# A change to a kernel

A Trainium2 kernel in raw Bass for eight cores. Each change is traced through the code before it is run; then its result is given, and at the end why.

## The inputs

The reference program's inputs, by name, type and shape, before any split over the cores:

~~~text
L0_attn_x: float32 [8, 2048, 1024]
L0_attn_Wq: float32 [1024, 1024]
L0_attn_Wk: float32 [1024, 1024]
L0_attn_Wv: float32 [1024, 1024]
L0_attn_Wo: float32 [1024, 1024]
L0_attn_gamma: float32 [1024]
L0_attn_beta: float32 [1024]
L0_attn_Wg1: float32 [1024, 64]
L0_attn_Wg2: float32 [64, 1024]
L0_ffn_W: float32 [1024, 1024]
L0_ffn_b: float32 [1024]
L0_ffn_lora_down: float32 [4, 100]
L0_ffn_lora_up: float32 [50, 4]
L0_ffn_down_aux: float32 [100, 1024]
L0_ffn_up_aux: float32 [1024, 50]
~~~

## The kernel

This version passes the check below. Parts that the changes do not touch are left out, as marked.

~~~python
import numpy as np
import ml_dtypes
import concourse.bass as bass
import concourse.mybir as mybir
from concourse.bass_utils import run_bass_kernel_spmd
F32 = mybir.dt.float32
BF16 = mybir.dt.bfloat16
I32 = mybir.dt.int32
AF = mybir.ActivationFunctionType
ALU = mybir.AluOpType
T = 2048
E = 1024
H = 16
DH = 64
CH = 128
NCH = T // CH
NPAIR = H // 2
NTILE = T // 128
TB = 256
NB = T // TB
EPS = 1e-5
NRING = 8
WQ, WK, WV, WF, WO = range(5)
BF = np.dtype(ml_dtypes.bfloat16)
def A(ten, row0, col0, dims, rowcount=None):
    stride = ten.shape[1]
    if rowcount is None:
        rowcount = ten.shape[0] - row0
    return bass.AP(ten, row0 * stride + col0, [[stride, rowcount]] + list(dims))
def _build_slopes(n):
    def po2(m):
        start = 2.0 ** (-(2.0 ** (-(np.log2(m) - 3))))
        return [start * start ** i for i in range(m)]
    if np.log2(n).is_integer():
        return po2(n)
    closest = 2 ** int(np.floor(np.log2(n)))
    return po2(closest) + _build_slopes(2 * closest)[0::2][: n - closest]
# ... lines 38 to 65 left out
        lamcb=lamcb.astype(BF), identb=np.eye(128, dtype=BF))
def block_steps(b, fill):
    g, h, t = 2 * b, 2 * b + 1, 2 * b + 4
    at = {i: [] for i in range(-1, 20)}
    after_o = max(fill.index(("O", b - 1, 3)), 7)
    after_f = fill.index(("F", b, 3))
    at[-1] += [("t1", b), ("s", g, 0)]
    at[0] += [("s", g, 1), ("kt", g)]
    if b == 1:
        at[1] += [("nt", 1)]
        at[3] += [("gd", b, 0)]
        at[4] += [("gd", b, 1)]
    else:
        at[1] += [("gd", b, 0)]
        at[3] += [("gd", b, 1)]
    at[2] += [("qkv", g), ("sv", g), ("kvm", g), ("ost", g), ("kvd", g + 1)]
    if b == 1:
        at[2] += [("y", 1)]
    at[4] += [("qh", h)]
    at[5] += [("no", g)]
    at[after_o] += [("nt", g), ("s", h, 0)]
    at[after_o + 1] += [("s", h, 1), ("kt", h), ("y", g)]
    at[after_o + 2] += [("qkv", h), ("sv", h), ("kvm", h), ("ost", h), ("kvd", h + 1)]
    if t < NTILE:
        at[5] += [("xst", t)]
        at[6] += [("xn", t), ("xst", t + 1)]
        at[8] += [("xn", t + 1)]
        at[max(after_f + 1, 9)] += [("xt", t)]
        at[max(after_f + 2, 12)] += [("xt", t + 1)]
    last = max(after_o + 5, 13)
    at[last] += [("no", h), ("qh", g + 2)]
    at[last + 1] += [("nt", h)]
    at[last + 3] += [("y", h)]
    s = list(at[-1])
    for i, u in enumerate(fill):
        s.append(u)
        s += at[i]
    return s
def four(kind, b):
    return [(kind, b, u) for u in range(4)]
def make_steps():
    s = [("xst", 0), ("xst", 1), ("xn", 0), ("xt", 0), ("xst", 2), ("xn", 1), ("xt", 1), ("xst", 3),
         ("xn", 2), ("xn", 3)]
    s += [("st", WQ, 0, 0), ("st", WQ, 1, 0), ("xt", 2), ("st", WQ, 2, 0), ("st", WQ, 3, 0),
          ("xt", 3), ("st", WQ, 4, 0), ("st", WQ, 0, 1), ("st", WQ, 1, 1), ("st", WQ, 5, 0),
          ("st", WQ, 2, 1), ("st", WQ, 3, 1), ("st", WQ, 6, 0), ("st", WQ, 4, 1), ("st", WQ, 5, 1),
          ("st", WQ, 7, 0), ("st", WQ, 6, 1), ("st", WQ, 7, 1)]
    for w, b in ((WK, 0), (WK, 1), (WV, 0)):
        s += [("st", w, k, b) for k in range(8)]
    s += [("small",), ("lp", 0), ("lp", 1), ("t1", 0), ("qh", 0), ("kvd", 0), ("s", 0, 0),
          ("V", 1, 0), ("lm", 0), ("lm", 1), ("s", 0, 1), ("kt", 0), ("V", 1, 1), ("gd", 0, 0),
          ("qkv", 0), ("sv", 0), ("kvm", 0), ("ost", 0), ("kvd", 1), ("qh", 1), ("wf", 0, 0),
          ("wf", 0, 1), ("V", 1, 2), ("gd", 0, 1), ("wf", 1, 0), ("wf", 1, 1), ("V", 1, 3),
          ("s", 1, 0), ("no", 0), ("wf", 2, 0), ("wf", 2, 1), ("wf", 3, 0), ("wf", 3, 1), ("s", 1, 1),
          ("kt", 1), ("wf", 4, 0), ("wf", 4, 1), ("nt", 0), ("qkv", 1), ("sv", 1), ("kvm", 1),
          ("ost", 1), ("kvd", 2), ("qh", 2), ("wf", 5, 0), ("wf", 5, 1), ("y", 0), ("wf", 6, 0),
          ("wf", 6, 1), ("wf", 7, 0), ("wf", 7, 1), ("xst", 4), ("no", 1), ("xn", 4), ("F", 0, 0),
          ("xst", 5), ("F", 0, 1), ("xn", 5), ("F", 0, 2), ("F", 0, 3), ("xt", 4), ("xt", 5)]
    s += [("cast", WO, k) for k in range(8)]
    s += block_steps(1, four("Q", 2) + four("K", 2) + four("O", 0) + four("F", 1) + four("V", 2))
    for b in range(2, NB - 1):
        s += block_steps(b, four("O", b - 1) + four("F", b) + four("Q", b + 1) + four("K", b + 1)
                         + four("V", b + 1))
    b = NB - 1
    g, h = 2 * b, 2 * b + 1
    s += [("t1", b), ("s", g, 0), ("O", b - 1, 0), ("s", g, 1), ("kt", g), ("qkv", g), ("gd", b, 0),
          ("O", b - 1, 1), ("gd", b, 1), ("sv", g), ("kvm", g), ("qh", h), ("ost", g), ("s", h, 0),
          ("O", b - 1, 2), ("s", h, 1), ("O", b - 1, 3), ("no", g), ("F", b, 0), ("qkv", h),
          ("sv", h), ("ost", h), ("nt", g), ("F", b, 1), ("F", b, 2), ("y", g), ("no", h),
          ("F", b, 3), ("nt", h), ("OL", 0, 0), ("OL", 0, 1), ("y", h), ("OL", 1, 0), ("OL", 1, 1)]
    return s
def build():
    nc = bass.Bass("TRN2", target_bir_lowering=False)
    dx = nc.dram_tensor("x", [T, E], F32, kind="ExternalInput").ap()
    dxt = nc.dram_tensor("xt", [NB * 128, 2048], F32, kind="ExternalInput").ap()
    dws = [nc.dram_tensor(n, [E, E], F32, kind="ExternalInput").ap()
           for n in ("wq", "wk", "wv", "wt", "wo")]
    dwg1 = nc.dram_tensor("wg1", [128, 512], F32, kind="ExternalInput").ap()
    dwg2 = nc.dram_tensor("wg2", [128, 512], F32, kind="ExternalInput").ap()
    dcol = nc.dram_tensor("cols", [128, 24], F32, kind="ExternalInput").ap()
    dldown = nc.dram_tensor("ldownt", [100, 4], F32, kind="ExternalInput").ap()
    dlup = nc.dram_tensor("lupt", [4, 50], F32, kind="ExternalInput").ap()
    ddaux = nc.dram_tensor("daux", [100, E], F32, kind="ExternalInput").ap()
    duaux = nc.dram_tensor("uauxt", [50, E], F32, kind="ExternalInput").ap()
    dmaskt = nc.dram_tensor("maskt", [128, H * CH], BF16, kind="ExternalInput").ap()
    dlamqb = nc.dram_tensor("lamqb", [128, 1024], BF16, kind="ExternalInput").ap()
    dlamkb = nc.dram_tensor("lamkb", [128, 1024], BF16, kind="ExternalInput").ap()
    dlamcb = nc.dram_tensor("lamcb", [128, 512], BF16, kind="ExternalInput").ap()
    didb = nc.dram_tensor("identb", [128, 128], BF16, kind="ExternalInput").ap()
    dy = nc.dram_tensor("y", [NB * 128, 2048], F32, kind="ExternalOutput").ap()
    cur = 16768
    off = {}
    def mk(name, shape, dt, at=None):
        nonlocal cur
        size = shape[1] * (2 if dt == BF16 else 4)
        if at is None:
            cur = (cur + 63) // 64 * 64
            at = cur
            cur += size
        off[name] = at
        return nc.alloc_sbuf_tensor_at(name, shape, dt, offset=at)
    WS = [mk(n, [128, 8192], BF16) for n in ("WQ", "WK", "WV", "WF", "WO")]
    WG1 = mk("WG1", [128, 1024], BF16)
    WG2 = mk("WG2", [128, 512], BF16)
    RING = [mk(f"RING{i}", [128, 1024], F32) for i in range(NRING)]
    XN = [mk(f"XN{i}", [128, 1024], BF16) for i in range(2)]
    XNT = [mk(f"XNT{i}", [128, 2048], BF16) for i in range(2)]
    QT = [mk(f"QT{i}", [128, 2048], BF16) for i in range(2)]
    KT = [mk(f"KT{i}", [128, 2048], BF16) for i in range(2)]
    VO = [mk(f"VO{i}", [128, 2048], BF16) for i in range(2)]
    G = mk("G", [128, 2048], BF16)
    TH = mk("TH", [128, 2048], F32)
    UN = mk("UN", [128, 1024], BF16)
    YT = mk("YT", [128, 2048], BF16)
    SAB = mk("SAB", [128, 2048], BF16)
    QH = [mk(f"QH{i}", [128, 1024], BF16) for i in range(2)]
    KTM = mk("KTM", [128, 1024], BF16)
    KVS = [mk(f"KVS{i}", [128, 512], BF16) for i in range(2)]
    KVD = mk("KVD", [128, 512], BF16)
    ON = mk("ON", [128, 1024], BF16)
    SG = [mk(f"SG{i}", [128, 512], F32) for i in range(2)]
    MASKT = mk("MASKT", [128, 2048], BF16)
    LAMQB = mk("LAMQB", [128, 1024], BF16)
    LAMKB = mk("LAMKB", [128, 1024], BF16)
    LAMCB = mk("LAMCB", [128, 512], BF16)
    IDB = mk("IDB", [128, 128], BF16)
    T1 = mk("T1", [128, 256], BF16)
    COLS = mk("COLS", [128, 24], F32)
    HALF = mk("HALF", [128, 16], F32)
    BSX = [mk(f"BSX{i}", [128, 12], F32) for i in range(2)]
    BSO = [mk(f"BSO{i}", [128, 12], F32) for i in range(2)]
    MVX = [mk(f"MVX{i}", [128, 2], F32) for i in range(2)]
    RSX = [mk(f"RSX{i}", [128, 1], F32) for i in range(2)]
    MVO = [mk(f"MVO{i}", [128, 2], F32) for i in range(2)]
    RSO = [mk(f"RSO{i}", [128, 2], F32) for i in range(2)]
    VEX = [mk(f"VEX{i}", [128, 1], F32) for i in range(2)]
    VEO = [mk(f"VEO{i}", [128, 1], F32) for i in range(2)]
    EXPO = mk("EXPO", [128, 1], F32)
    LUPB = mk("LUPB", [4, 50], BF16)
    LDB = mk("LDB", [100, 4], BF16)
    LUPL = mk("LUPL", [4, 50], F32)
    LDL = mk("LDL", [100, 4], F32)
# ... lines 208 to 210 left out
    DAUXL = mk("DAUXL", [100, 1024], F32, at=off["SG0"])
    UAUXL = mk("UAUXL", [50, 1024], F32, at=off["TH"] + 4096)
    DAUXB = mk("DAUXB", [100, 1024], BF16, at=off["YT"])
    LPB = mk("LPB", [4, 1024], BF16, at=off["YT"] + 2048)
    UAUXB = mk("UAUXB", [50, 1024], BF16, at=off["G"])
    LMB = mk("LMB", [50, 1024], BF16, at=off["G"] + 2048)
    PR = [nc.alloc_psum_tensor(f"pr{i}", [128, 512], F32) for i in range(4)]
    PS = nc.alloc_psum_tensor("ps", [128, 1024], F32)
    PO = nc.alloc_psum_tensor("po", [128, 1024], F32)
    BANK = [PR[0][:], PR[1][:], PS[:, 0:512], PS[:, 512:1024],
            PR[2][:], PR[3][:], PO[:, 0:512], PO[:, 512:1024]]
    def sem(name):
        return nc.alloc_semaphore(name)
# ... lines 224 to 226 left out
    s_id = sem("ident_loaded")
# ... lines 228 to 244 left out
    s_u = sem("unit_summed")
    s_ua = sem("unit_stored_act")
    s_ud = sem("unit_stored_dve")
# ... lines 248 to 259 left out
    s_un = sem("o_affine")
    s_y = sem("y_ready")
    s_res = sem("residual_added")
    STEPS = make_steps()
    LOADS = [("x", t) for t in range(4)]
    LOADS += [("w", w, k) for w in (WQ, WK, WV, WF) for k in range(8)]
    LOADS += [("x", 4), ("x", 5)]
    LOADS += [("w", WO, k) for k in range(8)]
    for b in range(NB):
# ... lines 269 to 271 left out
    RPOS = {e: n for n, e in enumerate(LOADS)}
    def loaded(e):
        return s_ring[RPOS[e] % NRING], 16 * (RPOS[e] // NRING + 1)
    def slot(e):
        return RING[RPOS[e] % NRING]
    TURNS = []
    for st in STEPS:
        if st[0] in ("Q", "K", "V", "F", "O", "OL", "lp", "lm", "wf", "t1", "xt", "kt", "nt", "kvm"):
            TURNS.append(st)
        elif st[0] == "gd":
            TURNS += [st + (0,), st + (1,)]
    TURN = {u: n for n, u in enumerate(TURNS)}
    OTHER = {"xt": s_xte, "kt": s_ktm, "nt": s_un, "kvm": s_kv}
    SUM, EMPTIED = {}, {}
    na, nd, nu = 20, 0, 20
    for u in TURNS:
        if u[0] in OTHER:
            EMPTIED[u] = (OTHER[u[0]], u[1] + 1)
            continue
        nu += 1
        SUM[u] = nu
        if u[0] in ("O", "OL", "wf"):
            nd += 1
            EMPTIED[u] = (s_ud, nd)
        else:
            na += 1
            EMPTIED[u] = (s_ua, na)
    def bank(u):
        return PR[TURN[u] % 4]
    def bank16(u):
        return PR[TURN[u] % 4][:].bitcast(BF16)
    def summed(u):
        return s_u, SUM[u]
    def bank_free(u):
        n = TURN[u]
        return EMPTIED[TURNS[n - 4]] if n >= 8 else (s_ua, (17, 18, 13, 14)[n % 4])
    def stored(kind, b, u):
        if (kind in "QK" and b < 2) or (kind, b) == ("V", 0):
            return s_ua, 8 * "QKV".index(kind) + 4 * b + u + 1
        return EMPTIED[(kind, b, u)]
    CASTS = [(w, k) for w in (WQ, WK, WV, WO) for k in range(8)]
    def cast_done(w, k):
        return s_cast, CASTS.index((w, k)) + 1
    def sp_program(sp):
        sp.dma_start(out=IDB[:], in_=didb).then_inc(s_id, 16)
        def store(b, h):
            sp.wait_ge(s_res, 4 * b + 2 * h + 2)
            n = RPOS[("r", b, h)]
            sp.dma_start(out=dy[b * 128:(b + 1) * 128, h * 1024:(h + 1) * 1024],
                         in_=RING[n % NRING][:]).then_inc(s_out[n % NRING], 16)
        nout = [0] * NRING
        for n, e in enumerate(LOADS):
            i = n % NRING
            if n >= NRING:
                old = LOADS[n - NRING]
                if old[0] == "x":
                    sp.wait_ge(s_xn, old[1] + 1)
                elif old[0] == "r":
                    store(old[1], old[2])
                    nout[i] += 1
                    sp.wait_ge(s_out[i], 16 * nout[i])
                elif old[1] == WF:
                    sp.wait_ge(*EMPTIED[("wf", old[2], 1)])
                else:
                    sp.wait_ge(*cast_done(old[1], old[2]))
            if e[0] == "x":
                src = dx[e[1] * 128:(e[1] + 1) * 128, :]
            elif e[0] == "r":
                src = dxt[e[1] * 128:(e[1] + 1) * 128, e[2] * 1024:(e[2] + 1) * 1024]
            else:
                src = dws[e[1]][e[2] * 128:(e[2] + 1) * 128, :]
            sp.dma_start(out=RING[i][:], in_=src).then_inc(s_ring[i], 16)
            if e == ("w", WV, 7):
                for dst, src in ((WG1L, dwg1), (WG2L, dwg2), (COLS, dcol), (DAUXL, ddaux),
                                 (UAUXL, duaux), (LUPL, dlup), (LDL, dldown)):
                    sp.dma_start(out=dst[:], in_=src).then_inc(s_c, 16)
                for dst, src in ((MASKT, dmaskt), (LAMQB, dlamqb), (LAMKB, dlamkb), (LAMCB, dlamcb)):
                    sp.dma_start(out=dst[:], in_=src).then_inc(s_m, 16)
        for e in LOADS[-NRING:]:
            if e[0] == "r" and e[1] < NB - 1:
                store(e[1], e[2])
                nout[RPOS[e] % NRING] += 1
        b = NB - 1
        for c in range(2):
            for u in range(2):
                n = RPOS[("r", b, u)]
                sp.wait_ge(s_res, 4 * b + 2 * c + u + 1)
                sp.dma_start(
                    out=bass.AP(dy.tensor, b * 128 * 2048 + u * 1024 + c * 128,
                                [[2048, 128], [256, 4], [1, 128]]),
                    in_=A(RING[n % NRING], 0, c * 128, [[256, 4], [1, 128]])).then_inc(s_last, 16)
        for i in range(NRING):
            if nout[i]:
                sp.wait_ge(s_out[i], 16 * nout[i])
        sp.wait_ge(s_last, 64)
    def dve_program(dve):
        nst = 0
        def mean_var(lo, hi, bst, mv):
            nonlocal nst
            dve.bn_stats(out=bst[:, 0:6], in_=lo)
            dve.bn_stats(out=bst[:, 6:12], in_=hi).then_inc(s_bst, 1)
            nst += 1
            dve.wait_ge(s_bst, nst)
            return dve.bn_aggr(out=mv[:], in_=bst[:])
        for st in STEPS:
# ... lines 377 to 429 left out
            elif kind == "kvm":
# ... lines 431 to 433 left out
                dve.tensor_tensor(out=KVS[(g + 1) % 2][:], in0=KVD[:], in1=bank(st)[:],
                                  op=ALU.add).then_inc(s_kv, 1)
            elif kind == "y":
                g = st[1]
                b, c = g // 2, g % 2
                dve.wait_ge(s_un, g + 1)
                dve.wait_ge(*EMPTIED[("gd", b, 1, 1)])
                if b >= 1 and c == 0:
                    dve.wait_ge(*summed(("O", b - 1, 3)))
                dve.scalar_tensor_tensor(
                    out=A(YT, 0, c * 128, [[256, 8], [1, 128]]),
                    in0=A(TH, 0, c * 128, [[256, 8], [1, 128]]), scalar=1.0,
                    in1=A(UN, 0, 0, [[128, 8], [1, 128]]),
                    op0=ALU.add, op1=ALU.mult).then_inc(s_y, 1)
            elif kind == "O":
                b, u = st[1], st[2]
                n = 4 * b + u
                dve.wait_ge(*summed(st))
                dve.wait_ge(*stored("F", b, u))
                if n >= 2:
                    dve.wait_ge(s_res, n - 1)
                dve.tensor_tensor(out=SG[n % 2][:], in0=bank(st)[:],
                                  in1=G[:, u * 512:(u + 1) * 512],
                                  op=ALU.mult).then_inc(s_ud, 1)
            elif kind == "OL":
                c, u = st[1], st[2]
                n = 4 * (NB - 1) + 2 * c + u
                dve.wait_ge(*summed(st))
                dve.wait_ge(*stored("F", NB - 1, 2 * u + 1))
                dve.wait_ge(s_res, n - 1)
                dve.tensor_tensor(out=SG[n % 2][:], in0=bank(st)[:],
                                  in1=A(G, 0, u * 1024 + c * 128, [[256, 4], [1, 128]]),
                                  op=ALU.mult).then_inc(s_ud, 1)
    def act_program(act):
        for st in STEPS:
            kind = st[0]
            if kind == "xt":
                t = st[1]
                act.wait_ge(s_xt, t + 1)
                act.activation(out=A(XNT[t // 2 % 2], 0, t % 2 * 128, [[256, 8], [1, 128]]),
                               in_=bank16(st), func=AF.Copy).then_inc(s_xte, 1)
            elif kind == "st" and st[2] == 7:
                w, b = st[1], st[3]
                for u in range(4):
                    act.wait_ge(s_u, 8 * w + 4 * b + u + 1)
                    act.activation(out=(QT, KT, VO)[w][b][:, u * 512:(u + 1) * 512],
                                   in_=BANK[4 * b + u], func=AF.Silu).then_inc(s_ua, 1)
            elif kind == "lp":
                act.wait_ge(*summed(st))
                act.activation(out=LPB[0:4, st[1] * 512:(st[1] + 1) * 512],
                               in_=bank(st)[0:4, :], func=AF.Copy).then_inc(s_ua, 1)
            elif kind == "lm":
                act.wait_ge(*summed(st))
                act.activation(out=LMB[0:50, st[1] * 512:(st[1] + 1) * 512],
                               in_=bank(st)[0:50, :], func=AF.Copy).then_inc(s_ua, 1)
            elif kind == "t1":
                act.wait_ge(*summed(st))
                act.activation(out=T1[:], in_=bank(st)[:, 0:256],
                               func=AF.Copy).then_inc(s_ua, 1)
            elif kind == "gd":
# ... lines 494 to 496 left out
                if b >= 1 and d == 0:
                    act.wait_ge(s_y, 2 * b)
                for r in range(2):
                    act.wait_ge(*summed(st + (r,)))
                    act.activation(out=A(TH, 0, (4 * d + r) * 256, [[512, 2], [1, 256]]),
                                   in_=A(bank(st + (r,)), 0, 0, [[256, 2], [1, 256]]),
                                   func=AF.Tanh, scale=0.5).then_inc(s_ua, 1)
            elif kind in ("Q", "K"):
                b, u = st[1], st[2]
                act.wait_ge(*summed(st))
                if kind == "Q" and u == 0:
                    act.wait_ge(s_qh, 2 * b - 2)
                dst = QT if kind == "Q" else KT
                act.activation(out=dst[b % 2][:, u * 512:(u + 1) * 512],
                               in_=bank(st)[:], func=AF.Silu).then_inc(s_ua, 1)
            elif kind == "V":
                b, u = st[1], st[2]
                act.wait_ge(*summed(st))
                act.activation(out=VO[b % 2][:, u * 512:(u + 1) * 512],
                               in_=bank(st)[:], func=AF.Silu).then_inc(s_ua, 1)
            elif kind == "F":
                b, u = st[1], st[2]
                act.wait_ge(*summed(st))
                if b >= 1:
                    act.wait_ge(*EMPTIED[("O", b - 1, u)])
                if b == 0 and u == 0:
                    act.wait_ge(s_c, 7 * 16)
                for i in range(2):
                    oc = 2 * u + i
                    ins = act.activation(out=G[:, oc * 256:(oc + 1) * 256],
                                         in_=bank(st)[:, i * 256:(i + 1) * 256],
                                         func=AF.Silu, bias=COLS[:, oc:oc + 1])
                ins.then_inc(s_ua, 1)
            elif kind == "no":
                g = st[1]
# ... lines 532 to 537 left out
            elif kind == "nt":
# ... lines 539 to 542 left out
                if g >= 1:
                    act.wait_ge(s_y, g)
                for f in range(8):
                    ins = act.activation(out=UN[:, f * 128:(f + 1) * 128],
                                         in_=bank16(st)[:, f * 128:(f + 1) * 128],
                                         func=AF.Identity, bias=HALF[:, 8 + f:9 + f],
                                         scale=HALF[:, f:f + 1])
                ins.then_inc(s_un, 1)
    def pe_program(pe):
        def transposes(st, src):
            for f in range(8):
                mm = pe.matmul(bank16(st)[:, f * 128:(f + 1) * 128], src(f), IDB[:],
                               start=(f == 0), stop=(f == 7), is_transpose=True)
            return mm
        for st in STEPS:
# ... lines 558 to 578 left out
            elif kind == "st":
                w, k, b = st[1], st[2], st[3]
                pe.wait_ge(*cast_done(w, k))
                if k == 0 and w == WQ:
                    pe.wait_ge(s_xte, 2 * b + 2)
                for u in range(4):
                    if k == 0 and w != WQ:
                        pe.wait_ge(s_ua, 8 * (w - 1) + 4 * b + u + 1)
                    if w == WV:
                        c, n = u // 2, u % 2
                        mm = pe.matmul(BANK[4 * b + u],
                                       XNT[b][:, k * 256 + c * 128:k * 256 + (c + 1) * 128],
                                       WS[w][:, k * 1024 + n * 512:k * 1024 + (n + 1) * 512],
                                       start=(k == 0), stop=(k == 7))
                    else:
                        for j in range(2):
                            oc = 2 * u + j
                            mm = pe.matmul(BANK[4 * b + u][:, j * 256:(j + 1) * 256],
                                           WS[w][:, k * 1024 + oc * 128:k * 1024 + (oc + 1) * 128],
                                           XNT[b][:, k * 256:(k + 1) * 256],
                                           start=(k == 0 and j == 0), stop=(k == 7 and j == 1))
                    if k == 7:
                        mm.then_inc(s_u, 1)
            elif kind == "lp":
                h = st[1]
                pe.wait_ge(*bank_free(st))
                pe.wait_ge(s_sm, 7)
                pe.matmul(bank(st)[0:4, :], LDB[:], DAUXB[:, h * 512:(h + 1) * 512],
                          start=True, stop=True).then_inc(s_u, 1)
            elif kind == "lm":
                h = st[1]
# ... lines 610 to 645 left out
            elif kind in ("Q", "K", "F", "O"):
# ... lines 647 to 658 left out
                for j in range(2):
                    oc = 2 * u + j
                    for k in range(8):
                        mm = pe.matmul(bank(st)[:, j * 256:(j + 1) * 256],
                                       WS[w][:, k * 1024 + oc * 128:k * 1024 + (oc + 1) * 128],
                                       src[:, k * 256:(k + 1) * 256],
                                       start=(j == 0 and k == 0), stop=(j == 1 and k == 7))
                mm.then_inc(s_u, 1)
            elif kind == "V":
                b, u = st[1], st[2]
                c, n = u // 2, u % 2
                pe.wait_ge(*bank_free(st))
                for k in range(8):
                    mm = pe.matmul(bank(st)[:],
                                   XNT[b % 2][:, k * 256 + c * 128:k * 256 + (c + 1) * 128],
                                   WS[WV][:, k * 1024 + n * 512:k * 1024 + (n + 1) * 512],
                                   start=(k == 0), stop=(k == 7))
                mm.then_inc(s_u, 1)
            elif kind == "OL":
                c, u = st[1], st[2]
                pe.wait_ge(*bank_free(st))
                pe.wait_ge(s_y, 2 * (NB - 1) + c + 1)
                for j in range(4):
                    oc = 4 * u + j
                    for k in range(8):
                        mm = pe.matmul(bank(st)[:, j * 128:(j + 1) * 128],
                                       WS[WO][:, k * 1024 + oc * 128:k * 1024 + (oc + 1) * 128],
                                       YT[:, k * 256 + c * 128:k * 256 + (c + 1) * 128],
                                       start=(j == 0 and k == 0), stop=(j == 3 and k == 7))
                mm.then_inc(s_u, 1)
            elif kind == "s":
                g, w = st[1], st[2]
                b, c = g // 2, g % 2
                pe.wait_ge(*stored("Q", b, 2 * w + 1))
                pe.wait_ge(*stored("K", b, 2 * w + 1))
                if g == 0 and w == 0:
                    pe.wait_ge(s_ua, 20)
                else:
                    pe.wait_ge(s_mk, 2 * g + w)
                for i in range(4):
                    col = (4 * w + i) * 256 + c * 128
                    for r in range(2):
                        mm = pe.matmul(PS[:, r * 512 + i * 128:r * 512 + (i + 1) * 128],
                                       KT[b % 2][r * 64:(r + 1) * 64, col:col + 128],
                                       QT[b % 2][r * 64:(r + 1) * 64, col:col + 128],
                                       start=(i == 0), stop=(i == 3), tile_position=(64 * r, 0))
                mm.then_inc(s_s, 1)
            elif kind == "qkv":
                g = st[1]
                pe.wait_ge(s_qh, g + 1)
                if g == 0:
                    pe.wait_ge(s_kv0, 1)
                    pe.wait_ge(s_ua, 16)
                else:
                    pe.wait_ge(s_kv, g)
                    pe.wait_ge(s_no, g)
# ... lines 715 to 747 left out
    def pool_program(pool):
        def cast(w, k):
            pool.wait_ge(*loaded(("w", w, k)))
            pool.tensor_copy(out=WS[w][:, k * 1024:(k + 1) * 1024],
                             in_=slot(("w", w, k))[:]).then_inc(s_cast, 1)
# ... lines 753 to 755 left out
        for st in STEPS:
# ... lines 757 to 815 left out
            elif kind == "O":
                b, u = st[1], st[2]
                n = 4 * b + u
                e = ("r", b, u // 2)
                pool.wait_ge(*EMPTIED[st])
                pool.wait_ge(*loaded(e))
                acc = slot(e)[:, (u % 2) * 512:(u % 2 + 1) * 512]
                pool.tensor_tensor(out=acc, in0=acc, in1=SG[n % 2][:],
                                   op=ALU.add).then_inc(s_res, 1)
            elif kind == "OL":
                c, u = st[1], st[2]
                n = 4 * (NB - 1) + 2 * c + u
                e = ("r", NB - 1, u)
                pool.wait_ge(*EMPTIED[st])
                pool.wait_ge(*loaded(e))
                acc = A(slot(e), 0, c * 128, [[256, 4], [1, 128]])
                pool.tensor_tensor(out=acc, in0=acc, in1=A(SG[n % 2], 0, 0, [[128, 4], [1, 128]]),
                                   op=ALU.add).then_inc(s_res, 1)
    with nc.Block() as block:
        block.sync(sp_program)
# ... lines 836 to 840 left out
_NC_CACHE = {}
# ... lines 842 to 850 left out
    def cont(a):
        return np.ascontiguousarray(a, dtype=f32)
# ... lines 853 to 870 left out
    xt = np.ascontiguousarray(
        xs.reshape(8, NB, TB, 8, 128).transpose(0, 1, 4, 3, 2).reshape(8, NB * 128, 2048))
# ... lines 873 to 878 left out
~~~

## The check

Each version is built for the chip and then run in the instruction-level simulator with its race detector on. The run must end, and the outputs must be finite and agree with the reference within bounds. A version can fail by a data race, a semaphore race, a deadlock, NaN or inf, wrong values, a read of memory that it has not written, or a refusal by the build. The simulator fills memory that was never written with NaN and refuses most reads of bytes that still belong to an earlier tile.

## Change 1, to the kernel above

~~~diff
--- before.py
+++ after.py
@@ -66,9 +66,10 @@
         lamcb=lamcb.astype(BF), identb=np.eye(128, dtype=BF))
 def block_steps(b, fill):
     g, h, t = 2 * b, 2 * b + 1, 2 * b + 4
-    at = {i: [] for i in range(-1, 20)}
+    n = len(fill)
+    at = {i: [] for i in range(-1, n)}
     after_o = max(fill.index(("O", b - 1, 3)), 7)
-    after_f = fill.index(("F", b, 3))
+    after_f = fill.index(("F", b, 3)) if ("F", b, 3) in fill else 0
     at[-1] += [("t1", b), ("s", g, 0)]
     at[0] += [("s", g, 1), ("kt", g)]
     if b == 1:
@@ -81,21 +82,21 @@
     at[2] += [("qkv", g), ("sv", g), ("kvm", g), ("ost", g), ("kvd", g + 1)]
     if b == 1:
         at[2] += [("y", 1)]
-    at[4] += [("qh", h)]
     at[5] += [("no", g)]
+    if t < NTILE:
+        at[3] += [("xst", t)]
+        at[5] += [("xn", t), ("xst", t + 1)]
+        at[6] += [("xn", t + 1)]
     at[after_o] += [("nt", g), ("s", h, 0)]
     at[after_o + 1] += [("s", h, 1), ("kt", h), ("y", g)]
     at[after_o + 2] += [("qkv", h), ("sv", h), ("kvm", h), ("ost", h), ("kvd", h + 1)]
     if t < NTILE:
-        at[5] += [("xst", t)]
-        at[6] += [("xn", t), ("xst", t + 1)]
-        at[8] += [("xn", t + 1)]
         at[max(after_f + 1, 9)] += [("xt", t)]
         at[max(after_f + 2, 12)] += [("xt", t + 1)]
-    last = max(after_o + 5, 13)
+    last = min(max(after_o + 5, 13), n - 3)
     at[last] += [("no", h), ("qh", g + 2)]
-    at[last + 1] += [("nt", h)]
-    at[last + 3] += [("y", h)]
+    at[last + 1] += [("nt", h), ("qh", h + 2)]
+    at[min(last + 3, n - 1)] += [("y", h)]
     s = list(at[-1])
     for i, u in enumerate(fill):
         s.append(u)
@@ -104,35 +105,40 @@
 def four(kind, b):
     return [(kind, b, u) for u in range(4)]
 def make_steps():
-    s = [("xst", 0), ("xst", 1), ("xn", 0), ("xt", 0), ("xst", 2), ("xn", 1), ("xt", 1), ("xst", 3),
-         ("xn", 2), ("xn", 3)]
-    s += [("st", WQ, 0, 0), ("st", WQ, 1, 0), ("xt", 2), ("st", WQ, 2, 0), ("st", WQ, 3, 0),
-          ("xt", 3), ("st", WQ, 4, 0), ("st", WQ, 0, 1), ("st", WQ, 1, 1), ("st", WQ, 5, 0),
-          ("st", WQ, 2, 1), ("st", WQ, 3, 1), ("st", WQ, 6, 0), ("st", WQ, 4, 1), ("st", WQ, 5, 1),
-          ("st", WQ, 7, 0), ("st", WQ, 6, 1), ("st", WQ, 7, 1)]
-    for w, b in ((WK, 0), (WK, 1), (WV, 0)):
-        s += [("st", w, k, b) for k in range(8)]
-    s += [("small",), ("lp", 0), ("lp", 1), ("t1", 0), ("qh", 0), ("kvd", 0), ("s", 0, 0),
-          ("V", 1, 0), ("lm", 0), ("lm", 1), ("s", 0, 1), ("kt", 0), ("V", 1, 1), ("gd", 0, 0),
-          ("qkv", 0), ("sv", 0), ("kvm", 0), ("ost", 0), ("kvd", 1), ("qh", 1), ("wf", 0, 0),
-          ("wf", 0, 1), ("V", 1, 2), ("gd", 0, 1), ("wf", 1, 0), ("wf", 1, 1), ("V", 1, 3),
-          ("s", 1, 0), ("no", 0), ("wf", 2, 0), ("wf", 2, 1), ("wf", 3, 0), ("wf", 3, 1), ("s", 1, 1),
-          ("kt", 1), ("wf", 4, 0), ("wf", 4, 1), ("nt", 0), ("qkv", 1), ("sv", 1), ("kvm", 1),
-          ("ost", 1), ("kvd", 2), ("qh", 2), ("wf", 5, 0), ("wf", 5, 1), ("y", 0), ("wf", 6, 0),
-          ("wf", 6, 1), ("wf", 7, 0), ("wf", 7, 1), ("xst", 4), ("no", 1), ("xn", 4), ("F", 0, 0),
-          ("xst", 5), ("F", 0, 1), ("xn", 5), ("F", 0, 2), ("F", 0, 3), ("xt", 4), ("xt", 5)]
+    s = [("xst", 0), ("xst", 1), ("xn", 0), ("xt", 0), ("xn", 1), ("xt", 1)]
+    s += [("st", WQ, 0, 0), ("st", WQ, 1, 0), ("xst", 2), ("xn", 2), ("xt", 2), ("st", WQ, 2, 0),
+          ("xst", 3), ("st", WQ, 3, 0), ("xn", 3), ("xt", 3), ("st", WQ, 4, 0), ("st", WQ, 0, 1),
+          ("st", WQ, 1, 1), ("st", WQ, 5, 0), ("st", WQ, 2, 1), ("st", WQ, 3, 1), ("st", WQ, 6, 0),
+          ("st", WQ, 4, 1), ("st", WQ, 5, 1), ("st", WQ, 7, 0), ("st", WQ, 6, 1), ("st", WQ, 7, 1)]
+    s += [("st", WK, k, 0) for k in range(8)]
+    s += [("small",), ("K", 1, 0), ("lp", 0), ("lp", 1), ("K", 1, 1), ("lm", 0), ("lm", 1),
+          ("wf", 0, 0), ("wf", 0, 1), ("K", 1, 2), ("wf", 1, 0), ("wf", 1, 1), ("wf", 2, 0),
+          ("wf", 2, 1), ("K", 1, 3), ("t1", 0)]
+    for k in range(3, 8):
+        s += [("wf", k, 0), ("wf", k, 1)]
+    s += [("cast", WV, k) for k in range(8)]
+    s += four("F", 0) + [("qh", 0), ("kvd", 0), ("qh", 1)] + four("V", 0)
+    s += [("s", 0, 0), ("V", 1, 0), ("s", 0, 1), ("kt", 0), ("V", 1, 1), ("gd", 0, 0), ("qkv", 0),
+          ("sv", 0), ("kvm", 0), ("ost", 0), ("kvd", 1), ("V", 1, 2), ("gd", 0, 1), ("s", 1, 0),
+          ("V", 1, 3), ("s", 1, 1), ("kt", 1), ("F", 1, 0), ("no", 0), ("xst", 4), ("F", 1, 1),
+          ("nt", 0), ("qkv", 1), ("sv", 1), ("kvm", 1), ("ost", 1), ("kvd", 2), ("qh", 2), ("F", 1, 2),
+          ("xn", 4), ("xst", 5), ("xt", 4), ("y", 0), ("xn", 5), ("F", 1, 3), ("xt", 5), ("no", 1),
+          ("qh", 3)]
     s += [("cast", WO, k) for k in range(8)]
-    s += block_steps(1, four("Q", 2) + four("K", 2) + four("O", 0) + four("F", 1) + four("V", 2))
-    for b in range(2, NB - 1):
+    s += block_steps(1, four("Q", 2) + four("K", 2) + four("O", 0) + four("V", 2))
+    for b in range(2, NB - 2):
         s += block_steps(b, four("O", b - 1) + four("F", b) + four("Q", b + 1) + four("K", b + 1)
                          + four("V", b + 1))
+    b = NB - 2
+    s += block_steps(b, four("O", b - 1) + four("Q", b + 1) + four("K", b + 1) + four("V", b + 1))
     b = NB - 1
     g, h = 2 * b, 2 * b + 1
-    s += [("t1", b), ("s", g, 0), ("O", b - 1, 0), ("s", g, 1), ("kt", g), ("qkv", g), ("gd", b, 0),
-          ("O", b - 1, 1), ("gd", b, 1), ("sv", g), ("kvm", g), ("qh", h), ("ost", g), ("s", h, 0),
-          ("O", b - 1, 2), ("s", h, 1), ("O", b - 1, 3), ("no", g), ("F", b, 0), ("qkv", h),
-          ("sv", h), ("ost", h), ("nt", g), ("F", b, 1), ("F", b, 2), ("y", g), ("no", h),
-          ("F", b, 3), ("nt", h), ("OL", 0, 0), ("OL", 0, 1), ("y", h), ("OL", 1, 0), ("OL", 1, 1)]
+    s += [("t1", b), ("s", g, 0), ("F", b - 1, 0), ("s", g, 1), ("kt", g), ("F", b - 1, 1),
+          ("gd", b, 0), ("qkv", g), ("sv", g), ("kvm", g), ("ost", g), ("F", b - 1, 2), ("gd", b, 1),
+          ("s", h, 0), ("F", b - 1, 3), ("s", h, 1), ("O", b - 1, 0), ("no", g), ("O", b - 1, 1),
+          ("qkv", h), ("sv", h), ("ost", h), ("O", b - 1, 2), ("nt", g), ("O", b - 1, 3), ("F", b, 0),
+          ("y", g), ("no", h), ("F", b, 1), ("F", b, 2), ("nt", h), ("F", b, 3), ("OL", 0, 0),
+          ("OL", 0, 1), ("y", h), ("OL", 1, 0), ("OL", 1, 1)]
     return s
 def build():
     nc = bass.Bass("TRN2", target_bir_lowering=False)
@@ -173,7 +179,7 @@
     QT = [mk(f"QT{i}", [128, 2048], BF16) for i in range(2)]
     KT = [mk(f"KT{i}", [128, 2048], BF16) for i in range(2)]
     VO = [mk(f"VO{i}", [128, 2048], BF16) for i in range(2)]
-    G = mk("G", [128, 2048], BF16)
+    G = [mk(f"G{i}", [128, 2048], BF16) for i in range(2)]
     TH = mk("TH", [128, 2048], F32)
     UN = mk("UN", [128, 1024], BF16)
     YT = mk("YT", [128, 2048], BF16)
@@ -189,6 +195,7 @@
     LAMKB = mk("LAMKB", [128, 1024], BF16)
     LAMCB = mk("LAMCB", [128, 512], BF16)
     IDB = mk("IDB", [128, 128], BF16)
+    WARM = mk("WARM", [128, 1], BF16)
     T1 = mk("T1", [128, 256], BF16)
     COLS = mk("COLS", [128, 24], F32)
     HALF = mk("HALF", [128, 16], F32)
@@ -212,8 +219,8 @@
     UAUXL = mk("UAUXL", [50, 1024], F32, at=off["TH"] + 4096)
     DAUXB = mk("DAUXB", [100, 1024], BF16, at=off["YT"])
     LPB = mk("LPB", [4, 1024], BF16, at=off["YT"] + 2048)
-    UAUXB = mk("UAUXB", [50, 1024], BF16, at=off["G"])
-    LMB = mk("LMB", [50, 1024], BF16, at=off["G"] + 2048)
+    UAUXB = mk("UAUXB", [50, 1024], BF16, at=off["G0"])
+    LMB = mk("LMB", [50, 1024], BF16, at=off["G0"] + 2048)
     PR = [nc.alloc_psum_tensor(f"pr{i}", [128, 512], F32) for i in range(4)]
     PS = nc.alloc_psum_tensor("ps", [128, 1024], F32)
     PO = nc.alloc_psum_tensor("po", [128, 1024], F32)
@@ -260,9 +267,11 @@
     s_un = sem("o_affine")
     s_y = sem("y_ready")
     s_res = sem("residual_added")
+    s_fin = sem("last_residual_added")
     STEPS = make_steps()
-    LOADS = [("x", t) for t in range(4)]
-    LOADS += [("w", w, k) for w in (WQ, WK, WV, WF) for k in range(8)]
+    LOADS = [("x", 0), ("x", 1), ("w", WQ, 0), ("w", WQ, 1), ("x", 2), ("w", WQ, 2), ("x", 3)]
+    LOADS += [("w", WQ, k) for k in range(3, 8)]
+    LOADS += [("w", w, k) for w in (WK, WF, WV) for k in range(8)]
     LOADS += [("x", 4), ("x", 5)]
     LOADS += [("w", WO, k) for k in range(8)]
     for b in range(NB):
@@ -282,20 +291,25 @@
             TURNS += [st + (0,), st + (1,)]
     TURN = {u: n for n, u in enumerate(TURNS)}
     OTHER = {"xt": s_xte, "kt": s_ktm, "nt": s_un, "kvm": s_kv}
+    STREAM = {}
+    for st in STEPS:
+        if st[0] == "st" and st[2] == 7:
+            STREAM[st] = [("st", "QK"[st[1]], st[3], u) for u in range(4)]
     SUM, EMPTIED = {}, {}
-    na, nd, nu = 20, 0, 20
-    for u in TURNS:
-        if u[0] in OTHER:
-            EMPTIED[u] = (OTHER[u[0]], u[1] + 1)
-            continue
-        nu += 1
-        SUM[u] = nu
-        if u[0] in ("O", "OL", "wf"):
-            nd += 1
-            EMPTIED[u] = (s_ud, nd)
-        else:
-            na += 1
-            EMPTIED[u] = (s_ua, na)
+    na, nd, nu = 0, 0, 0
+    for st in STEPS:
+        for u in STREAM.get(st, [st + (0,), st + (1,)] if st[0] == "gd" else [st]):
+            if u[0] in OTHER:
+                EMPTIED[u] = (OTHER[u[0]], u[1] + 1 + (u == ("nt", NCH - 1)))
+            elif u in TURN or st in STREAM:
+                nu += 1
+                SUM[u] = nu
+                if u[0] in ("O", "OL", "wf"):
+                    nd += 1
+                    EMPTIED[u] = (s_ud, nd)
+                else:
+                    na += 1
+                    EMPTIED[u] = (s_ua, na)
     def bank(u):
         return PR[TURN[u] % 4]
     def bank16(u):
@@ -304,12 +318,14 @@
         return s_u, SUM[u]
     def bank_free(u):
         n = TURN[u]
-        return EMPTIED[TURNS[n - 4]] if n >= 8 else (s_ua, (17, 18, 13, 14)[n % 4])
+        if n >= 8:
+            return EMPTIED[TURNS[n - 4]]
+        return EMPTIED[("st", "Q", n % 4 // 2, n % 2)]
     def stored(kind, b, u):
-        if (kind in "QK" and b < 2) or (kind, b) == ("V", 0):
-            return s_ua, 8 * "QKV".index(kind) + 4 * b + u + 1
-        return EMPTIED[(kind, b, u)]
+        return EMPTIED.get((kind, b, u)) or EMPTIED[("st", kind, b, u)]
     CASTS = [(w, k) for w in (WQ, WK, WV, WO) for k in range(8)]
+    def stream_bank(w, b, u):
+        return BANK[(2, 3, 6, 7)[u] if w == WK else 4 * b + u]
     def cast_done(w, k):
         return s_cast, CASTS.index((w, k)) + 1
     def sp_program(sp):
@@ -341,10 +357,11 @@
             else:
                 src = dws[e[1]][e[2] * 128:(e[2] + 1) * 128, :]
             sp.dma_start(out=RING[i][:], in_=src).then_inc(s_ring[i], 16)
-            if e == ("w", WV, 7):
+            if e == ("w", WK, 7):
                 for dst, src in ((WG1L, dwg1), (WG2L, dwg2), (COLS, dcol), (DAUXL, ddaux),
                                  (UAUXL, duaux), (LUPL, dlup), (LDL, dldown)):
                     sp.dma_start(out=dst[:], in_=src).then_inc(s_c, 16)
+            if e == ("w", WV, 7):
                 for dst, src in ((MASKT, dmaskt), (LAMQB, dlamqb), (LAMKB, dlamkb), (LAMCB, dlamcb)):
                     sp.dma_start(out=dst[:], in_=src).then_inc(s_m, 16)
         for e in LOADS[-NRING:]:
@@ -355,7 +372,10 @@
         for c in range(2):
             for u in range(2):
                 n = RPOS[("r", b, u)]
-                sp.wait_ge(s_res, 4 * b + 2 * c + u + 1)
+                if c == 0:
+                    sp.wait_ge(s_res, 4 * b + u + 1)
+                else:
+                    sp.wait_ge(s_fin, u + 1)
                 sp.dma_start(
                     out=bass.AP(dy.tensor, b * 128 * 2048 + u * 1024 + c * 128,
                                 [[2048, 128], [256, 4], [1, 128]]),
@@ -440,11 +460,15 @@
                 dve.wait_ge(*EMPTIED[("gd", b, 1, 1)])
                 if b >= 1 and c == 0:
                     dve.wait_ge(*summed(("O", b - 1, 3)))
-                dve.scalar_tensor_tensor(
-                    out=A(YT, 0, c * 128, [[256, 8], [1, 128]]),
-                    in0=A(TH, 0, c * 128, [[256, 8], [1, 128]]), scalar=1.0,
-                    in1=A(UN, 0, 0, [[128, 8], [1, 128]]),
-                    op0=ALU.add, op1=ALU.mult).then_inc(s_y, 1)
+                for i in range(2 if g == NCH - 1 else 1):
+                    n = 4 if g == NCH - 1 else 8
+                    if i == 1:
+                        dve.wait_ge(s_un, g + 2)
+                    dve.scalar_tensor_tensor(
+                        out=A(YT, 0, i * 1024 + c * 128, [[256, n], [1, 128]]),
+                        in0=A(TH, 0, i * 1024 + c * 128, [[256, n], [1, 128]]), scalar=1.0,
+                        in1=A(UN, 0, i * 512, [[128, n], [1, 128]]),
+                        op0=ALU.add, op1=ALU.mult).then_inc(s_y, 1)
             elif kind == "O":
                 b, u = st[1], st[2]
                 n = 4 * b + u
@@ -453,7 +477,7 @@
                 if n >= 2:
                     dve.wait_ge(s_res, n - 1)
                 dve.tensor_tensor(out=SG[n % 2][:], in0=bank(st)[:],
-                                  in1=G[:, u * 512:(u + 1) * 512],
+                                  in1=G[b % 2][:, u * 512:(u + 1) * 512],
                                   op=ALU.mult).then_inc(s_ud, 1)
             elif kind == "OL":
                 c, u = st[1], st[2]
@@ -461,10 +485,21 @@
                 dve.wait_ge(*summed(st))
                 dve.wait_ge(*stored("F", NB - 1, 2 * u + 1))
                 dve.wait_ge(s_res, n - 1)
+                if c * u:
+                    dve.wait_ge(s_fin, 1)
                 dve.tensor_tensor(out=SG[n % 2][:], in0=bank(st)[:],
-                                  in1=A(G, 0, u * 1024 + c * 128, [[256, 4], [1, 128]]),
+                                  in1=A(G[(NB - 1) % 2], 0, u * 1024 + c * 128, [[256, 4], [1, 128]]),
                                   op=ALU.mult).then_inc(s_ud, 1)
+                if c == 1:
+                    dve.wait_ge(*EMPTIED[st])
+                    dve.wait_ge(*loaded(("r", NB - 1, u)))
+                    acc = A(slot(("r", NB - 1, u)), 0, c * 128, [[256, 4], [1, 128]])
+                    dve.tensor_tensor(out=acc, in0=acc,
+                                      in1=A(SG[n % 2], 0, 0, [[128, 4], [1, 128]]),
+                                      op=ALU.add).then_inc(s_fin, 1)
     def act_program(act):
+        act.wait_ge(s_id, 16)
+        act.activation(out=WARM[:], in_=IDB[:, 0:1], func=AF.Silu)
         for st in STEPS:
             kind = st[0]
             if kind == "xt":
@@ -475,9 +510,9 @@
             elif kind == "st" and st[2] == 7:
                 w, b = st[1], st[3]
                 for u in range(4):
-                    act.wait_ge(s_u, 8 * w + 4 * b + u + 1)
-                    act.activation(out=(QT, KT, VO)[w][b][:, u * 512:(u + 1) * 512],
-                                   in_=BANK[4 * b + u], func=AF.Silu).then_inc(s_ua, 1)
+                    act.wait_ge(*summed(("st", "QK"[w], b, u)))
+                    act.activation(out=(QT, KT)[w][b][:, u * 512:(u + 1) * 512],
+                                   in_=stream_bank(w, b, u), func=AF.Silu).then_inc(s_ua, 1)
             elif kind == "lp":
                 act.wait_ge(*summed(st))
                 act.activation(out=LPB[0:4, st[1] * 512:(st[1] + 1) * 512],
@@ -504,7 +539,7 @@
             elif kind in ("Q", "K"):
                 b, u = st[1], st[2]
                 act.wait_ge(*summed(st))
-                if kind == "Q" and u == 0:
+                if kind == "Q" and u == 0 and b >= 2:
                     act.wait_ge(s_qh, 2 * b - 2)
                 dst = QT if kind == "Q" else KT
                 act.activation(out=dst[b % 2][:, u * 512:(u + 1) * 512],
@@ -517,13 +552,13 @@
             elif kind == "F":
                 b, u = st[1], st[2]
                 act.wait_ge(*summed(st))
-                if b >= 1:
-                    act.wait_ge(*EMPTIED[("O", b - 1, u)])
+                if b >= 2:
+                    act.wait_ge(*EMPTIED[("O", b - 2, u)])
                 if b == 0 and u == 0:
                     act.wait_ge(s_c, 7 * 16)
                 for i in range(2):
                     oc = 2 * u + i
-                    ins = act.activation(out=G[:, oc * 256:(oc + 1) * 256],
+                    ins = act.activation(out=G[b % 2][:, oc * 256:(oc + 1) * 256],
                                          in_=bank(st)[:, i * 256:(i + 1) * 256],
                                          func=AF.Silu, bias=COLS[:, oc:oc + 1])
                 ins.then_inc(s_ua, 1)
@@ -547,6 +582,8 @@
                                          in_=bank16(st)[:, f * 128:(f + 1) * 128],
                                          func=AF.Identity, bias=HALF[:, 8 + f:9 + f],
                                          scale=HALF[:, f:f + 1])
+                    if g == NCH - 1 and f == 3:
+                        ins.then_inc(s_un, 1)
                 ins.then_inc(s_un, 1)
     def pe_program(pe):
         def transposes(st, src):
@@ -582,21 +619,14 @@
                 if k == 0 and w == WQ:
                     pe.wait_ge(s_xte, 2 * b + 2)
                 for u in range(4):
-                    if k == 0 and w != WQ:
-                        pe.wait_ge(s_ua, 8 * (w - 1) + 4 * b + u + 1)
-                    if w == WV:
-                        c, n = u // 2, u % 2
-                        mm = pe.matmul(BANK[4 * b + u],
-                                       XNT[b][:, k * 256 + c * 128:k * 256 + (c + 1) * 128],
-                                       WS[w][:, k * 1024 + n * 512:k * 1024 + (n + 1) * 512],
-                                       start=(k == 0), stop=(k == 7))
-                    else:
-                        for j in range(2):
-                            oc = 2 * u + j
-                            mm = pe.matmul(BANK[4 * b + u][:, j * 256:(j + 1) * 256],
-                                           WS[w][:, k * 1024 + oc * 128:k * 1024 + (oc + 1) * 128],
-                                           XNT[b][:, k * 256:(k + 1) * 256],
-                                           start=(k == 0 and j == 0), stop=(k == 7 and j == 1))
+                    if k == 0 and w == WK:
+                        pe.wait_ge(*EMPTIED[("st", "Q", u // 2, 2 + u % 2)])
+                    for j in range(2):
+                        oc = 2 * u + j
+                        mm = pe.matmul(stream_bank(w, b, u)[:, j * 256:(j + 1) * 256],
+                                       WS[w][:, k * 1024 + oc * 128:k * 1024 + (oc + 1) * 128],
+                                       XNT[b][:, k * 256:(k + 1) * 256],
+                                       start=(k == 0 and j == 0), stop=(k == 7 and j == 1))
                     if k == 7:
                         mm.then_inc(s_u, 1)
             elif kind == "lp":
@@ -668,6 +698,8 @@
                 b, u = st[1], st[2]
                 c, n = u // 2, u % 2
                 pe.wait_ge(*bank_free(st))
+                if b == 0 and u == 0:
+                    pe.wait_ge(*cast_done(WV, 7))
                 for k in range(8):
                     mm = pe.matmul(bank(st)[:],
                                    XNT[b % 2][:, k * 256 + c * 128:k * 256 + (c + 1) * 128],
@@ -677,10 +709,11 @@
             elif kind == "OL":
                 c, u = st[1], st[2]
                 pe.wait_ge(*bank_free(st))
-                pe.wait_ge(s_y, 2 * (NB - 1) + c + 1)
-                for j in range(4):
-                    oc = 4 * u + j
-                    for k in range(8):
+                for k in range(8):
+                    if k % 4 == 0:
+                        pe.wait_ge(s_y, 2 * (NB - 1) + c + 1 + c * (k // 4))
+                    for j in range(4):
+                        oc = 4 * u + j
                         mm = pe.matmul(bank(st)[:, j * 128:(j + 1) * 128],
                                        WS[WO][:, k * 1024 + oc * 128:k * 1024 + (oc + 1) * 128],
                                        YT[:, k * 256 + c * 128:k * 256 + (c + 1) * 128],
@@ -692,7 +725,7 @@
                 pe.wait_ge(*stored("Q", b, 2 * w + 1))
                 pe.wait_ge(*stored("K", b, 2 * w + 1))
                 if g == 0 and w == 0:
-                    pe.wait_ge(s_ua, 20)
+                    pe.wait_ge(*EMPTIED[("st", "K", 0, 1)])
                 else:
                     pe.wait_ge(s_mk, 2 * g + w)
                 for i in range(4):
@@ -708,7 +741,7 @@
                 pe.wait_ge(s_qh, g + 1)
                 if g == 0:
                     pe.wait_ge(s_kv0, 1)
-                    pe.wait_ge(s_ua, 16)
+                    pe.wait_ge(*EMPTIED[("st", "K", 0, 3)])
                 else:
                     pe.wait_ge(s_kv, g)
                     pe.wait_ge(s_no, g)
@@ -822,7 +855,7 @@
                 acc = slot(e)[:, (u % 2) * 512:(u % 2 + 1) * 512]
                 pool.tensor_tensor(out=acc, in0=acc, in1=SG[n % 2][:],
                                    op=ALU.add).then_inc(s_res, 1)
-            elif kind == "OL":
+            elif kind == "OL" and st[1] == 0:
                 c, u = st[1], st[2]
                 n = 4 * (NB - 1) + 2 * c + u
                 e = ("r", NB - 1, u)
~~~

### Trace

1. Hunks in order.
- `block_steps`: `at` sized by the fill. xst/xn move earlier, `qh` is issued two groups ahead, and `last` is clamped.
- `make_steps`: WK streams only b=0. K(1), V(0), F(0) and F(1) become turns, and F(6) moves to the last block.
- G becomes G0/G1, WARM is added, and the aliases move to G0.
- `s_fin` is new, and LOADS is reordered.
- SUM/EMPTIED are counted over STEPS. `bank_free`, `stored` and `stream_bank` change.
- SP: constants are sent after WK 7, and the last stores wait on `s_fin`.
- DVE: the last `y` is split in two, and OL c=1 adds on DVE.
- ACT: WARM, stream drains, G parity, an extra `s_un`.
- PE: the stream, V and OL loops. Pool: only OL c=0.

2. Indices. Block 1 fill is Q2, K2, O0, V2, so n=16 and after_o=11. `last = min(max(16,13),13)` = 13; the other keys are 13, 14 and `min(16,15)`=15, all present. Without F in the fill after_f=0, giving xt at 9 and 12. Block 2 has n=20, after_f=7, last=13 and y at 16. Block 6 has n=16, after_o=7 and last=13. No key is missing.

3. Is every `qh` issued once? The prelude gives 0 to 3; blocks 1 to 6 give 2b+2 and 2b+3, which is 4 to 15. Each follows Q(b+1) in the fill. ACT's Q(b) waits `s_qh` 2b-2: Q2 needs 2 and Q7 needs 12 (qh 11 is in block 4). The lines guarding the QH slot are left out; the steps place qh 3 after qkv 1 and qh h+2 after qkv h, so waits of that kind can be met.

4. Counters. ACT increments `s_ua` in STEPS order, and the new loop counts in that order: Q stream 1..4 and 5..8, K stream 9..12, then K(1,0)=13, lp 14, 15. PE raises `s_u` in the same order, four at each `k == 7`. The literals 20 and 16 became `EMPTIED[("st", "K", 0, 1)]` and `EMPTIED[("st", "K", 0, 3)]`. `stored` finds K(1) and V(0) as turns, and Q(0), Q(1), K(0) as streams. The counts agree.

5. PSUM banks at the start. Turns 0 to 3 are xt 0..3 on PR0..PR3. Stream Q b=0 writes PR0, PR1 and PS after `s_xte` 2; b=1 writes PR2, PR3 and PO after 4. WK uses BANK 2, 3, 6, 7 and waits for Q (0,2), (0,3), (1,2), (1,3), which are exactly those banks. Turns 4 to 7 (K10, lp0, lp1, K11) wait for Q(0,0), Q(0,1), Q(1,0), Q(1,1): PR0..PR3. The first `s` needs PS and waits for K u=1; qkv 0 needs PO and waits for K u=3. Each bank is drained before it is rewritten.

6. Can the ring stall? Positions: x0 x1 wq0 wq1 x2 wq2 x3 wq3..7 (to 11), wk 12..19, wf 20..27, wv 28..35, x4 x5 36, 37, wo 38..45. wk0 waits for x2 (`s_xn` 3) and wk2 for x3. wf waits for WK casts, wv for wf emptied, x4 for the wv0 cast, and wo 6 and 7 for xn 4 and 5, which precede the WO casts. The small constants follow wk7, so `small` needs only WQ casts to have run. The masks follow wv7, which needs wf7, and qh 0 comes after every wf. No cycle appears. Cast order stays WQ, WK, WV, WO, as `CASTS` assumes. The later LOADS lines and the Pool cast handler are left out.

7. XNT lifetimes. xt 4, 5 overwrite XNT0 after K0, F(0) and V(0) in PE order; xt 6, 7 overwrite XNT1 in block 1 after V(1) and F(1). Block 2 places xt 8 at index 9, past F(2,3) at 7. F(6) in block 7 reads XNT0, last written by xt 12, 13 in block 4; block 6 issues no xt because t=16. V(0) waits `cast_done(WV, 7)` before reading WS[WV]. For K(1), PE has already waited for WK 7 and `s_xte` 4.

8. G. F(b) writes G[b%2] after O(b-2,u), and O(b) waits for stored F(b,u). F(7) goes to G1 after O(5); OL reads `G[(NB - 1) % 2]`, which is G1. G0 also holds UAUXB and LMB. Every lm and wf precedes F(0) in PE order, and ACT waits for F(0)'s sum before writing. The Trainium skill's TensorE page states that matmuls complete in program order, so that sum covers the earlier reads of those bytes.

9. Space, in bytes: 16768 + 81920 (WS) + 3072 + 32768 (RING) + 4096 + 32768 (XNT, QT, KT, VO) + 8192 (G) = 179584. TH through SG bring 213376; MASKT, LAM* and IDB 222848; WARM 222912; the small tiles about 225216. The active partition is 229376. Three lines among the declarations are left out; even 4096 bytes for the two float32 WG staging tiles, unaliased, would end at 229312.

10. The split tail. ACT raises `s_un` to 16 at f=3 of nt 15 and to 17 at f=7, and EMPTIED for nt 15 is 15+1+1=17. DVE's first half waits 16 and uses UN 0..511; the second waits 17 and uses 512..1023. `s_y` becomes 16 then 17. OL c=0 waits 15 twice; c=1 waits 16 at k=0 and 17 at k=4, so k 0..3 reads only the YT half already written. ACT runs in FIFO order, so the f=3 increment covers f=0..2.

11. Does k outermost break accumulation in OL? Start is only at k=0, j=0. By the Trainium skill's PSUM page it clears the bits of the whole bank; j=1..3 at k=0 then find clear bits and overwrite, and k≥1 accumulates everywhere. Stop stays on the last matmul. The sums are the same.

12. OL c=1 on DVE. n=30 waits `s_res` 29 for SG0 and n=31 waits 30 for SG1; Pool supplies 28 from O plus 2. After the product, `dve.wait_ge(*EMPTIED[st])` orders the SG read behind its write, which the VectorE hazard requires. acc takes columns c*128 at step 256, disjoint from the c=0 store, and `loaded` covers the slot. SP takes c=0 at 29 and 30, and c=1 at `s_fin` 1 and 2. Operands are SBUF tensors starting at partition 0: legal.

13. WARM reads IDB after `s_id` 16 and is never read back. TH and YT: y(14) follows O(6,3) in steps and waits for its sum; gd(7,0) waits `s_y` 14, met by y 13 at the end of block 6. y 1 in block 1 follows nt 1 and precedes gd(1,0). Nothing waits on a later step.

14. No fault was found in the printed lines. The riskiest new access is the OL read of YT while the second half of `y` is being written, closed by `pe.wait_ge(s_y, 2 * (NB - 1) + c + 1 + c * (k // 4))`. What risk remains lies in the unprinted waits. The forecast is a pass.

Verdict before the run: it passes the check (chance of passing: 85 in 100).

### Result

The version passed the check.

## Why change 1 passed

A near version failed with a data race:

~~~text
RaceCondition: Single-core race (core 0)
WRITE(SG1_82) without proper synchronization with prior op READ(SG1_82) which is Pool instruction #186, but this WRITE is only synchronized with Pool instructions through #185.
Prior Instruction I-746 :  PL TensorTensor out=[dt.float32@RING7_57_set:[[1024, 128], [256, 4], [1, 128]]] in=[dt.float32@RING7_57_set:[[1024, 128], [256, 4], [1, 128]], dt.float32@SG1_82_set:[[512, 128], [1, 512]]] op=AluOpType.add  update:S[residual_added]++1
[cut]
~~~

From that version to this one:

~~~diff
--- before.py
+++ after.py
@@ -485,5 +485,5 @@
                 dve.wait_ge(*summed(st))
                 dve.wait_ge(*stored("F", NB - 1, 2 * u + 1))
-                dve.wait_ge(s_res, n - 1 - c * u)
+                dve.wait_ge(s_res, n - 1)
                 if c * u:
                     dve.wait_ge(s_fin, 1)
~~~

After this change Pool raises `s_res` 30 times: 28 for the O units and 2 for OL with c=0. The DVE product for c=1, u=1 has n=31 and rewrites SG1. SG1's previous reader is Pool's OL add for c=0, u=1 (n=29), which supplies the 30th count. `dve.wait_ge(s_res, n - 1)` asks for 30, so that read is over before the rewrite, and 30 is still reached although Pool no longer adds c=1.

The near version asks for `n - 1 - c * u`, which is 29. That reaches only as far as the n=28 add, a reader of SG0. The added `s_fin` wait does not help: count 1 comes from DVE's own n=30 add, which also read SG0. The message fits. The unordered read is Pool instruction #186, a TensorTensor reading SG1 into RING7 with OL's `[256, 4], [1, 128]` pattern, and the write is ordered only through #185. The writer's id is not printed, but on Pool only the n=29 add reads SG1 with that pattern, and the only later write of SG1 is the n=31 product, the only one whose wait differs.

The rule comes from the code and the message: a buffer's rewrite on another engine than its last reader's must wait for the count that this reader raises, or for one that covers that read. The simulator pass does not settle the chip; that is not run.

The trace in hindsight. The forecast was right. Step 12 decided it: "n=31 waits 30 for SG1; Pool supplies 28 from O plus 2" is exactly the order that the near version loses, though step 14 ranked the YT read as riskier. Step 6 has one false statement: "`small` needs only WQ casts to have run". The loads up to wk7 also wait on `s_xn`, up to 4: wk0 waits for 3 (x2) and wk2 for 4 (x3). No cycle follows from that. Step 1 is also wrong to say that F(0) and F(1) "become turns": F units were turns before the change, and only their places in the order move; K(1) and V(0) are the ones that become turns. The recounted numbers of the other steps agree with the code. The pass settles the doubts left open on unprinted lines, for the simulator: QH reuse in step 3, the cast handler in step 6, and the three lines left out in step 9, where the 4096 bytes were a guess.

To carry over. When the last units of a double-buffered stage move to another engine, recount the old engine's final semaphore total and check that each rewrite still waits for the count raised by that buffer's last reader, or for one that covers that read; a new semaphore raised after reads of the other buffer does not replace it.
